# A change to a kernel

A Trainium2 kernel in raw Bass. Each change is traced through the code before it is run; then its result is given, and at the end why.

## The inputs

From the reference program:

~~~python
kernel_name = 'mk_xattn_ffn_d4_seqx_r8_31d0da'
~~~

The reference program's inputs, by name, type and shape:

~~~text
x: float32 [128, 64, 128]
ctx_768: float32 [128, 64, 96]
L0_xattn_Wq: float32 [128, 1024]
L0_xattn_Wk: float32 [96, 1024]
L0_xattn_Wv: float32 [96, 1024]
L0_xattn_Wo: float32 [1024, 128]
L0_xattn_bo: float32 [128]
L0_ffn_shared_w1: float32 [256, 128]
L0_ffn_shared_w2: float32 [128, 256]
L0_ffn_expert_w1: float32 [8, 256, 128]
L0_ffn_expert_w2: float32 [8, 128, 256]
L0_ffn_router_w: float32 [8, 128]
L0_ffn_ln_gamma: float32 [128]
L0_ffn_ln_beta: float32 [128]
L1_xattn_Wq: float32 [128, 128]
L1_xattn_bq: float32 [128]
L1_xattn_Wk: float32 [96, 128]
L1_xattn_bk: float32 [128]
L1_xattn_Wv: float32 [96, 128]
L1_xattn_bv: float32 [128]
L1_xattn_Wo: float32 [128, 128]
L1_xattn_bo: float32 [128]
L1_ffn_w1: float32 [128, 512]
L1_ffn_b1: float32 [512]
L1_ffn_w2: float32 [512, 128]
L1_ffn_b2: float32 [128]
L2_xattn_Wq: float32 [128, 1024]
L2_xattn_Wk: float32 [96, 1024]
L2_xattn_Wv: float32 [96, 1024]
L2_xattn_Wo: float32 [1024, 128]
L2_xattn_bo: float32 [128]
L2_ffn_m1: float32 [128, 64]
L2_ffn_m2: float32 [64, 8, 64]
L2_ffn_mb: float32 [8, 64]
L2_ffn_w1: float32 [128, 8, 64]
L2_ffn_w2: float32 [64, 8, 128]
L2_ffn_b2: float32 [128]
L3_xattn_w_q: float32 [128, 1024]
L3_xattn_w_k: float32 [96, 1024]
L3_xattn_w_v: float32 [96, 1024]
L3_xattn_w_out: float32 [1024, 128]
L3_xattn_b_out: float32 [128]
L3_ffn_gate_w: float32 [8, 128]
L3_ffn_experts_gate_up: float32 [8, 352, 128]
L3_ffn_experts_down: float32 [8, 128, 176]
L3_ffn_shared_gate_w: float32 [352, 128]
L3_ffn_shared_up_w: float32 [352, 128]
L3_ffn_shared_down_w: float32 [128, 352]
L3_ffn_shared_expert_gate_w: float32 [1, 128]
~~~

## The kernel

This version passes the check below. Parts that the changes do not touch are left out, as marked.

~~~python
from contextlib import ExitStack
import numpy as np
import concourse.bass as bass
from concourse import mybir
F32 = mybir.dt.float32
F32R = mybir.dt.float32r
ALU = mybir.AluOpType
ACT = mybir.ActivationFunctionType
AX = mybir.AxisListType
P = 128
D = 128
CTX = 96
SEQ = 64
NT = 64
G = 4
NG = NT // G
GT = G * P
EPS = 1e-5
class Core:
    def __init__(self, nc, ctx, dram):
        self.nc, self.dram = nc, dram
        def sb(name, shape, dt=F32):
            return ctx.enter_context(nc.sbuf_tensor(name, shape, dt))
# ... lines 24 to 33 left out
        self.spacer, self.one = sb("spacer", [P, 1]), sb("one", [P, 1])
# ... lines 35 to 38 left out
        self.psum = ctx.enter_context(nc.psum_tensor("bank", [P, 8, 512], F32))
        self.bank = [self.psum[:, i, :] for i in range(8)]
        self.ahead = Ahead(self, ctx)
class Ahead:
    def __init__(self, c, ctx):
        nc = self.nc = c.nc
        self.dram = c.dram
# ... lines 46 to 50 left out
        def sem(name):
            taken.append(nc.alloc_semaphore(name))
            return taken[-1]
        ctx.callback(lambda: nc.clear_and_free_semaphores(taken))
# ... lines 55 to 67 left out
        def cols(n, rows=P):
# ... lines 69 to 82 left out
    def load_attention(self, sp, tag, loaded):
        for dst, name in ((self.wq, "wq"), (self.wk, "wk"), (self.wv, "wv"), (self.wo, "wo")):
            sp.dma_start(dst, self.dram[tag + name]).then_inc(loaded, 16)
    def load_small(self, sp):
        for dst, name in ((self.order, "first8"), (self.affine, "L0affine"), (self.router0, "L0router"),
                          (self.router3, "L3router")):
            sp.dma_start(dst, self.dram[name]).then_inc(self.small_in, 16)
    def load_narrow(self, sp):
        for name, dst in self.narrow.items():
            sp.dma_start(dst, self.dram["L1" + name]).then_inc(self.narrow_in, 16)
    def load_piecewise(self, sp):
        for name, dst in self.piecewise.items():
            sp.dma_start(dst, self.dram["L1" + name]).then_inc(self.piecewise_in, 16)
    def load_masked(self, sp):
        for name, dst in self.masked.items():
            sp.dma_start(dst, self.dram["L2" + name]).then_inc(self.masked_in, 16)
        sp.dma_start(self.before64, self.dram["before64"]).then_inc(self.masked_in, 16)
    def load_ternary(self, sp):
        for m in range(2):
            sp.dma_start(self.natural[m], self.dram[f"L0w{m + 1}"]).then_inc(self.ternary_in[m], 16)
    def load_experts(self, sp):
        for dst, name in ((self.gate, "L3gate"), (self.up, "L3up"), (self.down, "L3down"), (self.owner, "L3owner")):
            sp.dma_start(dst, self.dram[name]).then_inc(self.experts_in, 16)
    def quantise(self, dve):
# ... lines 107 to 119 left out
        for m, rows in ((0, 18), (1, 9)):
            width = 18 * P // rows
            W, Q = (a.rearrange("p a b -> p (a b)").rearrange("p (r w) -> p r w", r=rows)
# ... lines 123 to 146 left out
def phase(nc, stack):
# ... lines 148 to 152 left out
    def sb(name, shape, dt=F32):
        return stack.enter_context(nc.sbuf_tensor(name, shape, dt))
    def sem(name):
        taken.append(nc.alloc_semaphore(name))
        return taken[-1]
# ... lines 158 to 161 left out
        last = nc.vector.tensor_scalar(c.xh[:, t % G, :], c.x[:, t, :], c.stats[:, t, 0:1], c.rstd[:, t:t + 1],
                                       ALU.subtract, ALU.mult)
# ... lines 164 to 166 left out
        last = nc.scalar.activation(c.xh[:, t % G, :], c.x[:, t, :], ACT.Identity, scale=c.rstd[:, t:t + 1],
                                    bias=c.offset[:, t:t + 1])
# ... lines 169 to 172 left out
        last = nc.tensor.transpose(bank[:, t * P:(t + 1) * P], c.xh[:, t, :], c.ident[:, :])
    last.then_inc(xt_done, 1)
def keep_transposed(nc, act, c, bank, j, slot, xt_done, xT_ready, affine=None):
# ... lines 176 to 203 left out
def product(nc, out, w, x):
    (w_hi, w_lo), (x_hi, x_lo) = w, x
    nc.tensor.matmul(out, w_hi, x_hi, start=True, stop=False)
    if w_lo is not None:
        nc.tensor.matmul(out, w_lo, x_hi, start=False, stop=False)
    return nc.tensor.matmul(out, w_hi, x_lo, start=False, stop=True)
# ... lines 210 to 215 left out
        last = nc.vector.bn_stats(c.bn[:, t, :], c.x[:, i * G + t, :])
# ... lines 217 to 220 left out
        last = nc.vector.bn_aggr(c.group_stats[:, t, :], c.bn[:, t, :])
# ... lines 222 to 224 left out
class TokenScales:
    def __init__(self, c, tag, sb, sem, tiles=(0, NT), twice=False):
# ... lines 227 to 234 left out
    def steps(self, dve):
# ... lines 236 to 258 left out
        def end():
# ... lines 260 to 262 left out
            vector.scalar_tensor_tensor(out=c.offset[:, self.tiles], in0=c.stats[:, self.tiles, 0], scalar=-1.0, in1=r,
                                        op0=ALU.mult, op1=ALU.mult).then_inc(self.ready, 1)
        return [sums, middle, end] if self.twice else [sums, end]
def first_contexts(sp, c, name, ct, ct_in):
    for j in range(2):
        sp.dma_start(ct[j][0:CTX, :], c.dram[name][:, j * GT:(j + 1) * GT]).then_inc(ct_in[j], 16)
def later_contexts(sp, c, name, ct, ct_in, users_done, per_group, extra):
    for j in range(2, NG):
        sp.wait_ge(users_done, (j - 1) * per_group + extra)
        sp.dma_start(ct[j % 2][0:CTX, :], c.dram[name][:, j * GT:(j + 1) * GT]).then_inc(ct_in[j % 2], 16)
def split_context(nc, pool, c, ct, ct_hi, ct_lo, j, slot, turn, ct_in, ct_split):
    pool.wait_ge(ct_in[slot], 16 * (turn + 1))
    nc.gpsimd.tensor_tensor(ct_hi[slot][:, :], ct[slot][:, :], c.one[0:CTX, :].to_broadcast([CTX, GT]), ALU.mult)\
        .then_inc(ct_split, 1)
    pool.wait_ge(ct_split, 2 * j + 1)
    nc.gpsimd.tensor_tensor(ct_lo[slot][:, :], ct[slot][:, :], ct_hi[slot][:, :].bitcast(F32), ALU.subtract)\
        .then_inc(ct_split, 1)
class Rotation:
    FILLS = ("P0", "P1", "T0", "T1", "P2", "P3", "V0", "V1", "V2", "V3")
    def __init__(self, banks):
        self.banks = banks
    def bank(self, step, fill):
        return self.banks[(2 * step + self.FILLS.index(fill)) % 4]
def wide_attention(c, tag, heads, dh, scale):
    nc, dram = c.nc, c.dram
    K, Q, NS = CTX, heads // 4, NG * (heads // 4)
    paired = dh == SEQ
    rows = P if paired else K
    with ExitStack() as st:
        sb, sem0 = phase(nc, st)
# ... lines 293 to 299 stand in the diff
            k_hi, k_lo = (sb(f"wk{n}{tag}", [K, heads * dh], F32R) for n in ("_hi", "_lo"))
        else:
# ... lines 302 to 321 stand in the diff
        max_ready, S_read, exp_done, total_ready, inv_ready, prob_ready = (
            sem(n) for n in ("max_ready", "S_read", "exp_done", "total_ready", "inv_ready", "prob_ready"))
        out_read, x_done, bn_done, stats_done = (sem(n) for n in ("out_read", "x_done", "bn_done", "stats_done"))
        rounds = heads // 4
        scales = TokenScales(c, f"A{tag}", sb, sem, (0, NT) if paired else (4 * G, NT))
        first_scales = None if paired else TokenScales(c, f"AF{tag}", sb, sem, (0, 4 * G))
        next_scales = TokenScales(c, f"AN{tag}", sb, sem, (0, 2 * G), twice=tag == "L0")
        next_at = 12 * Q
        if not paired:
# ... lines 331 to 340 left out
        def per_segment(a):
            return a.unsqueeze(2).to_broadcast([P, 16, SEQ])
        with nc.Block() as block:
            @block.sync
            def _(sp):
                def load_x(q):
                    part = slice(q * NT // 4, (q + 1) * NT // 4)
                    sp.dma_start(c.x[:, part, :], dram["x"][:, part, :]).then_inc(x_in[q], 16)
                if not paired:
                    load_x(0)
                    sp.dma_start(c.ident[:, :], dram["ident"]).then_inc(ident_in, 16)
# ... lines 352 to 358 stand in the diff
                    c.ahead.load_ternary(sp)
                    c.ahead.load_small(sp)
                    c.ahead.load_narrow(sp)
                if tag == "L2":
# ... lines 363 to 376 stand in the diff
                                            per_segment(inv[:, slot, :]), ALU.mult).then_inc(prob_ready, 1)
                def group(i, slot, turn=None):
                    for k in range(Q):
# ... lines 380 to 386 stand in the diff
                    group(2 * j, 0, j)
                group(NG - 1, 1)
                multiply(NS - 1, 1)
            @block.tensor
            def _(pe):
                for always_free, n in ((Veven_kept, 2), (Vodd_kept, 2), (P_kept, 4), (T_kept, 4), (S_read, 1), (out_read, 1)):
                    pe.sem_inc(always_free, n)
                if paired:
                    first_group_given(pe, xh_ready, 1, xt_done, xT_ready, xT_split)
                pe.wait_ge(w_in, 64)
                for r in range(rounds):
                    for u in range(4):
                        h = r * 4 + u
                        if not paired:
                            nc.tensor.matmul(c.bank[2 * r][:, u * K:(u + 1) * K], wq[:, h, :], wk[:, h, :],
                                             start=True, stop=True)
                        last = nc.tensor.matmul(fold_bank[r][0:K, u * D:(u + 1) * D], wv[:, h, :], wo[:, h, :],
                                                start=True, stop=True)
                    last.then_inc(folded, 1)
# ... lines 406 to 417 stand in the diff
                    elif u % 2 == 0:
                        cols = slice((2 * k + u // 2) * P, (2 * k + u // 2 + 1) * P)
                        last = product(nc, out, (q_hi[:, cols], q_lo[:, cols]), x_parts)
                    else:
                        cols = slice((2 * k + u // 2) * P, (2 * k + u // 2 + 1) * P)
# ... lines 423 to 432 stand in the diff
                    for u in range(4):
                        cols = slice((4 * half + u) * P, (4 * half + u + 1) * P)
                        last = nc.tensor.transpose(rot.bank(step, f"T{half}")[:, u * P:(u + 1) * P],
                                                   prob[:, prob_slot, cols], c.ident[:, :])
# ... lines 437 to 446 left out
                def output(n, i, k, v_slot):
                    for s in range(4):
                        h = 2 * (s % 2) + s // 2 if paired else s
                        for u in range(2):
                            for b in range(2):
                                for t in range(2):
                                    last = nc.tensor.matmul(
                                        o_bank[b * SEQ:(b + 1) * SEQ, t, u * D:(u + 1) * D],
                                        probT[t * SEQ:(t + 1) * SEQ, 2 * s + u, b * SEQ:(b + 1) * SEQ],
                                        values[t * SEQ:(t + 1) * SEQ, v_slot, 2 * u + b, h, :],
                                        start=(k == 0 and s == 0 and u == 0), stop=(k == Q - 1 and s == 3 and u == 1),
                                        skip_group_check=True)
                    last.then_inc(O_done, 1)
                def scores(m, i, slot, k):
                    for p in range(2):
                        for t in range(4):
                            for b in range(2):
                                for h in range(2):
                                    tok = slice((2 * t + b) * SEQ, (2 * t + b + 1) * SEQ)
                                    ctx = 4 * (t // 2) + 2 * b + t % 2
                                    ctx = slice(ctx * SEQ, (ctx + 1) * SEQ)
                                    out = s_bank[b * SEQ:(b + 1) * SEQ, h, (4 * p + t) * SEQ:(4 * p + t + 1) * SEQ]
                                    if paired:
                                        hr = slice(h * SEQ, (h + 1) * SEQ)
# ... lines 471 to 477 stand in the diff
                    for k in range(Q):
                        m, step = i * Q + k, slot * Q + k
                        back = (i, k - 2) if k >= 2 else (i - 1, k + Q - 2) if Q > 2 else (i - 1, k)
                        older = k >= 2 or started(i, 1)
# ... lines 482 to 488 stand in the diff
                        projection(m, i, slot, k, 1, step)
                        pe.wait_ge(Veven_kept, 2 * m + 2)
                        pe.wait_ge(Vodd_kept, 2 * m + 2)
                        if older:
                            transposed_probs(n, 0, bstep % 2, step)
                            transposed_probs(n, 1, bstep % 2, step)
# ... lines 495 to 497 left out
                            pe.wait_ge(S_read, m + 1)
                            transpose_group(nc, pe, c, xt_bank, i + 1, xh_ready, xt_done)
# ... lines 500 to 507 stand in the diff
                        pe.wait_ge(P_kept, 4 * m + 7)
                        value(m, slot, k, 2, step)
                        if older:
# ... lines 511 to 518 stand in the diff
                    step = (n + 2) % (2 * Q)
                    pe.wait_ge(Veven_kept, 2 * NS + 2)
                    pe.wait_ge(Vodd_kept, 2 * NS + 2)
                    if n == NS - 1:
                        pe.wait_ge(T_kept, 2 * n + 4)
                        keep_warm(nc, c, rot.bank(step, "T0"), 14)
# ... lines 525 to 531 stand in the diff
                if not paired:
                    first_scales.root(act)
                def keep_folded(r):
                    act.wait_ge(folded, r + 1)
                    hs = slice(r * 4, (r + 1) * 4)
# ... lines 537 to 543 stand in the diff
                    nc.scalar.activation(q_hi[:, :], wq[:, :], ACT.Copy).then_inc(hi_kept, 1)
                    nc.scalar.activation(k_hi[:, :], wk[:, :], ACT.Copy).then_inc(hi_kept, 1)
                keep_folded(0)
                keep_folded(1)
                if paired:
# ... lines 549 to 553 left out
                def keep_projection(m, u, step):
                    act.wait_ge(P_done, 4 * m + u + 1)
                    nc.scalar.activation(proj[:, u, :], rot.bank(step, f"P{u}")[0:rows, :], ACT.Copy,
# ... lines 557 to 563 stand in the diff
                    nc.scalar.activation(probT[:, 4 * half:4 * half + 4, :].rearrange("p s q -> p (s q)"),
                                         rot.bank(step, f"T{half}")[:, :], ACT.Copy).then_inc(T_kept, 1)
                def exponentials(n, prob_slot):
# ... lines 567 to 602 left out
            def _(dve):
# ... lines 604 to 610 left out
                if not paired:
# ... lines 612 to 616 left out
                def keep_rest(r):
                    hs = slice(r * 4, (r + 1) * 4)
                    if not paired:
                        dve.wait_ge(hi_kept, 2 * r + 1)
                        nc.vector.scalar_tensor_tensor(out=A_lo[:, hs, :].rearrange("p h k -> p (h k)"),
                                                       in0=c.bank[2 * r][:, 0:4 * K], scalar=scale,
# ... lines 623 to 631 stand in the diff
                        .then_inc(lo_kept, 1)
                    dve.wait_ge(hi_kept, 2)
                    nc.vector.tensor_tensor(k_lo[:, :], wk[:, :], k_hi[:, :].bitcast(F32), ALU.subtract)\
                        .then_inc(lo_kept, 1)
# ... lines 636 to 643 stand in the diff
                    split_transposed(nc, dve, c, 0, 0, xT_ready, xT_split)
                dve.wait_ge(bo_in, 16)
                def maxima(n, prob_slot):
                    dve.wait_ge(S_done, n + 1)
# ... lines 648 to 652 left out
                def totals(n, prob_slot):
                    dve.wait_ge(exp_done, n + 1)
                    nc.vector.tensor_reduce(total[:, prob_slot, :], segments(prob[:, prob_slot, :]), axis=AX.X,
                                            op=ALU.add).then_inc(total_ready, 1)
                    dve.wait_ge(total_ready, n + 1)
# ... lines 658 to 664 stand in the diff
                    xg = c.x[:, bass.ts(i, G), :].rearrange("p (u t) d -> p t u d", u=2)
                    nc.vector.tensor_tensor(xg, o_bank[:, :, 0:2 * D].rearrange("p t (u d) -> p t u d", u=2), xg, ALU.add)\
                        .then_inc(out_read, 1)
                def finish(i):
                    xg = c.x[:, bass.ts(i, G), :]
                    dve.wait_ge(out_read, i + 2)
                    nc.vector.tensor_tensor(xg, xg, bo[:, :].unsqueeze(1).to_broadcast([P, G, D]), ALU.add)\
# ... lines 672 to 676 left out
                def group(i, slot):
                    for k in range(Q):
# ... lines 679 to 684 stand in the diff
                            scale_steps.pop(0)()
                        if m >= next_at and (m - next_at) % 2 == 0 and next_steps:
# ... lines 687 to 712 left out
def narrow_attention(c, tag, heads, dh, scale):
    nc, dram = c.nc, c.dram
    K, Q, R, W = CTX, 4, 4, dh + 1
    NS = NG * Q
    with ExitStack() as st:
        sb, sem0 = phase(nc, st)
        sem = lambda name: sem0(f"{name}_{tag}")
# ... lines 720 to 724 left out
        ct = [sb(f"nct{s}", [K, GT]) for s in range(2)]
        ct_hi, ct_lo = ([sb(f"nct{n}{s}", [K, GT], F32R) for s in range(2)] for n in ("_hi", "_lo"))
# ... lines 727 to 729 left out
        values = sb("nvalues", [P, 2, G, heads, W])
# ... lines 731 to 740 left out
        ct_in, ct_split, w_split = [sem("ct_in0"), sem("ct_in1")], sem("ct_split"), sem("w_split")
        ones_set, bias_done, bias_ready = sem("ones_set"), sem("bias_done"), sem("bias_ready")
        xh_ready, xt_done, xT_ready, xT_split = sem("xh_ready"), sem("xt_done"), sem("xT_ready"), sem("xT_split")
        Q_done, K_done, V_done, q_kept, k_kept, v_kept, qm_ready = (
            sem(n) for n in ("Q_done", "K_done", "V_done", "q_kept", "k_kept", "v_kept", "qm_ready"))
        S_done, T_done, O_done, T_kept = (sem(n) for n in ("S_done", "T_done", "O_done", "T_kept"))
# ... lines 747 to 751 left out
        scales = TokenScales(c, f"A{tag}", sb, sem)
# ... lines 753 to 762 left out
        with nc.Block() as block:
# ... lines 764 to 770 left out
            def _(pool):
                nc.gpsimd.memset(values[:, :, :, :, :], 1.0).then_inc(ones_set, 1)
                split_context(nc, pool, c, ct, ct_hi, ct_lo, 0, 0, 0, ct_in, ct_split)
                def split_tokens(j, slot):
                    pool.wait_ge(xT_ready, j + 1)
                    nc.gpsimd.tensor_tensor(c.xT_hi[slot][:, :], c.xT[slot][:, :], c.one[:, :].to_broadcast([P, GT]),
                                            ALU.mult).then_inc(xT_split, 1)
                    pool.wait_ge(xT_split, 2 * j + 1)
                    nc.gpsimd.tensor_tensor(c.xT_lo[slot][:, :], c.xT[slot][:, :], c.xT_hi[slot][:, :].bitcast(F32),
                                            ALU.subtract).then_inc(xT_split, 1)
                def mask_queries(j, slot):
                    pool.wait_ge(q_kept, j + 1)
                    for k in range(Q):
                        nc.gpsimd.tensor_tensor(qm[:, slot, k, :], qT[:, :], band_mask[:, k:k + 1].to_broadcast([P, GT]),
                                                ALU.mult).then_inc(qm_ready, 1)
# ... lines 786 to 806 left out
            def _(pe):
# ... lines 808 to 811 left out
                def project_k(j, slot, bank):
                    pe.wait_ge(ct_split, 2 * j + 2)
                    product(nc, bank[:, :], (wk_hi[:, :], wk_lo[:, :]), (ct_hi[slot][:, :], ct_lo[slot][:, :]))\
                        .then_inc(K_done, 1)
                def project_v(slot, bank):
# ... lines 817 to 819 left out
                    last.then_inc(V_done, 1)
# ... lines 821 to 826 left out
                def scores(k, slot):
                    for j in range(2):
                        for t in range(G):
                            for b in range(2):
                                tok = slice((2 * t + b) * SEQ, (2 * t + b + 1) * SEQ)
                                ctx = 4 * (t // 2) + 2 * b + t % 2
                                ctx = slice(ctx * SEQ, (ctx + 1) * SEQ)
                                for r in range(2):
                                    band = slice((2 * (k // 2) + r) * 32, (2 * (k // 2) + r + 1) * 32)
# ... lines 836 to 839 left out
                    last.then_inc(S_done, 1)
                def output(k, slot):
                    for r in range(2):
                        for j in range(2):
                            for u in range(2):
                                for b in range(2):
                                    for t in range(2):
                                        head = head_of(k, r, j)
                                        col = (u * heads + head) * W
                                        last = nc.tensor.matmul(o_bank[b * SEQ:(b + 1) * SEQ, t, col:col + W],
                                                                probT[t * SEQ:(t + 1) * SEQ, 4 * r + 2 * j + u,
                                                                      b * SEQ:(b + 1) * SEQ],
                                                                values[t * SEQ:(t + 1) * SEQ, slot, 2 * u + b, head, :],
                                                                start=True, stop=True)
                    last.then_inc(O_done, 1)
# ... lines 855 to 949 left out
            def _(act):
# ... lines 951 to 960 left out
                def keep_v(j, slot, bank):
                    act.wait_ge(V_done, j + 1)
# ... lines 963 to 1012 left out
            def _(dve):
# ... lines 1014 to 1023 left out
                def softmax(n, k):
                    slot = k % 2
                    dve.wait_ge(S_done, n + 1)
# ... lines 1027 to 1072 left out
        self.engine, self.sem, self.base, self.per, self.n = engine, sem, i * per, per, 0
# ... lines 1074 to 1079 left out
class Experts:
    def __init__(self, c, tag, E, F, gated, paired, router_width, chain_length, norm_twice=False):
        self.norm_twice = norm_twice
        self.c, self.tag, self.E, self.F, self.gated, self.paired = c, tag, E, F, gated, paired
# ... lines 1084 to 1089 left out
    def run(self, load_weights, prepare_dve, prepare_pe, prepare_act, route, weights, weights_at, affine, row_scale):
        c, tag, E, F, gated, R = self.c, self.tag, self.E, self.F, self.gated, self.R
        nc = c.nc
        C = self.C = self.first_chunk(E - 1) + 2
# ... lines 1094 to 1096 left out
        sb, sem = self.sb, self.sem
# ... lines 1098 to 1111 left out
        part = sb(f"part{tag}", [P, 2, G, D])
# ... lines 1113 to 1118 left out
        with nc.Block() as block:
# ... lines 1120 to 1134 left out
            def _(pe):
# ... lines 1136 to 1140 left out
                def output(i, ex):
                    n = self.first_chunk(ex)
                    pe.wait_ge(h_ready, i * C + n + 2 + NB)
                    behind = 1 if E % 2 and ex == 0 else NY
                    pe.wait_ge(Y_read, i * E + ex - behind + 1 + NY)
                    for t in range(G):
                        for j in range(2):
                            last = nc.tensor.matmul(y_bank[ex % NY][:, t * D:(t + 1) * D],
                                                    h[:, (n + j) % NH, t * P:(t + 1) * P],
                                                    W2[:, 2 * ex + j, :], start=(t == 0 and j == 0),
                                                    stop=(t == G - 1 and j == 1), skip_group_check=True)
                    last.then_inc(Y_done, 1)
# ... lines 1153 to 1291 left out
def ternary_moe(c):
    nc, dram = c.nc, c.dram
    E = 9
    x = Experts(c, "M0", E, P, False, False, 8, 10, norm_twice=True)
    with ExitStack() as st:
        x.sb, sem0 = phase(nc, st)
        x.sem = sem = lambda name: sem0(f"{name}_M0")
        sb = x.sb
# ... lines 1300 to 1338 left out
def gated_moe(c):
    nc, dram = c.nc, c.dram
    C, F, R, LAG, SLOTS = 14, 126, 9, 4, 5
    with ExitStack() as st:
        sb, sem0 = phase(nc, st)
        sem = lambda name: sem0(f"{name}_M3")
# ... lines 1345 to 1351 left out
        raw = c.ahead.gate, c.ahead.up, c.ahead.down
# ... lines 1353 to 1362 left out
        gate_bank, up_bank, g_bank, yT_bank, bank = c.bank[0:2], c.bank[2:4], c.bank[4:6], c.bank[6], c.bank[7]
        hi_kept, lo_kept, down_kept, owner_kept, gates_zero = (
            sem(n) for n in ("hi_kept", "lo_kept", "down_kept", "owner_kept", "gates_zero"))
# ... lines 1366 to 1373 left out
        scales = TokenScales(c, "M3", sb, sem)
# ... lines 1375 to 1379 left out
        with nc.Block() as block:
# ... lines 1381 to 1563 left out
            def _(dve):
                def keep_lo(first, end):
                    for k in range(first, end):
                        m, part = lo_order[k][0], pieces[lo_order[k][1]]
# ... lines 1568 to 1649 left out
def piecewise_ffn(c):
    nc, dram = c.nc, c.dram
    N, LAG = 4, 3
    with ExitStack() as st:
        sb, sem0 = phase(nc, st)
        sem = lambda name: sem0(f"{name}_P1")
# ... lines 1656 to 1659 left out
        rest, G0, G1, part, h = (sb(n, [P, N, GT]) for n in ("prest", "pG0", "pG1", "ppart", "ph"))
        four = sb("pfour", [P, P])
        y, y_grid = sb("py", [P, G, D]), sb("py_grid", [P, G, D])
# ... lines 1663 to 1676 left out
        with nc.Block() as block:
# ... lines 1678 to 1688 left out
            def _(pe):
# ... lines 1690 to 1709 left out
                def output(i, n, slot):
                    pe.wait_ge(h_ready, i * N + n + 3)
                    if n == 0:
                        pe.wait_ge(out_read, i + 1)
                    for t in range(G):
                        last = nc.tensor.matmul(o_bank[slot][:, t * D:(t + 1) * D], h[:, n, t * P:(t + 1) * P],
                                                w2[:, n, :], start=(t == 0 and n == 0),
                                                stop=(t == G - 1 and n == N - 1), skip_group_check=True)
                    last.then_inc(O_done, 1)
# ... lines 1719 to 1794 left out
            def _(dve):
# ... lines 1796 to 1808 left out
                def weighted(i, n):
                    dve.wait_ge(rest_ready, i * N + n + 1)
                    dve.wait_ge(diff_ready, i * N + n + 1)
                    nc.vector.tensor_tensor(part[:, n, :], rest[:, n, :], G1[:, n, :], ALU.mult).then_inc(part_ready, 1)
# ... lines 1813 to 1817 left out
                def add_bias(i, slot):
# ... lines 1819 to 1821 left out
                    nc.vector.tensor_tensor(y[:, :, :], o_bank[slot][:, :].rearrange("p (t d) -> p t d", t=G),
                                            b2[:, :].unsqueeze(1).to_broadcast([P, G, D]), ALU.add).then_inc(out_read, 1)
# ... lines 1824 to 1856 left out
def masked_ffn(c):
    nc, dram = c.nc, c.dram
    DL, F, PARTS = 64, 512, 8
    with ExitStack() as st:
        sb, sem0 = phase(nc, st)
        sem = lambda name: sem0(f"{name}_K2")
        m1, m2, w1, w2, b2 = (c.ahead.masked[n] for n in ("m1", "m2", "w1", "w2", "b2"))
        triangle, earlier = c.ahead.before64, sb("earlier", [P, P], F32R)
# ... lines 1865 to 1886 left out
        with nc.Block() as block:
# ... lines 1888 to 1905 left out
            def _(pe):
# ... lines 1907 to 1926 left out
                def turn(i, t):
# ... lines 1928 to 1944 left out
                def output(i, t):
                    pe.wait_ge(chosen_ready, i * G + t + 3)
                    if t == 0:
                        pe.wait_ge(sum_done, i + 1)
                    for f in range(4):
                        last = nc.tensor.matmul(o_bank[:, t * D:(t + 1) * D], chosenT[:, t % 2, f * P:(f + 1) * P],
                                                w2[:, f, :], start=(t == 0 and f == 0), stop=(t == G - 1 and f == 3),
                                                skip_group_check=True)
                    last.then_inc(Y_done, 1)
# ... lines 1954 to 2072 left out
def store_stream(c):
    nc = c.nc
    with ExitStack() as st:
        _, sem = phase(nc, st)
        stored = sem("stored")
        with nc.Block() as block:
            @block.sync
            def _(sp):
                for q in range(4):
                    s = slice(q * NT // 4, (q + 1) * NT // 4)
                    sp.dma_start(c.dram["out"][:, s, :], c.x[:, s, :]).then_inc(stored, 16)
                sp.wait_ge(stored, 64)
ATTENTIONS = {
    "L0": dict(heads=8, dh=128, scale=128.0 ** -0.5),
    "L1": dict(heads=16, dh=8, scale=8.0 ** -0.5),
    "L2": dict(heads=16, dh=64, scale=64.0 ** -0.5),
    "L3": dict(heads=16, dh=64, scale=64.0 ** -0.5),
}
FFNS = {"L0": ternary_moe, "L1": piecewise_ffn, "L2": masked_ffn, "L3": gated_moe}
def build(nc, dram, only=None):
    with ExitStack() as ctx:
        c = Core(nc, ctx, dram)
# ... lines 2095 to 2099 left out
        if only not in (None, "fL3"):
            store_stream(c)
def lay_out(inp):
    a = {k: np.asarray(v) for k, v in inp.items()}
    o = {
        "x": a["x"].reshape(NT, P, D).transpose(1, 0, 2),
# ... lines 2106 to 2111 stand in the diff
        h, dh = cfg["heads"], cfg["dh"]
        o[f"{layer}bo"] = np.broadcast_to(bo, (P, D))
        if layer == "L1":
            o["L1wq"], o["L1wk"], o["L1wv"], o["L1wo"] = wq, wk, wv, wo
            o["L1bq"], o["L1bk"] = a["L1_xattn_bq"][:, None], a["L1_xattn_bk"][:, None]
            o["L1bv"] = np.broadcast_to(a["L1_xattn_bv"][:, None], (P, P))
            o["L1mask"] = np.tile(np.repeat(np.eye(4, dtype=np.float32) * np.float32(cfg["scale"]), dh, axis=0), (4, 1))
            continue
        o[f"{layer}wq"] = wq if dh == SEQ else wq.reshape(-1, h, dh).transpose(2, 1, 0)
        o[f"{layer}wk"] = wk if dh == SEQ else wk.reshape(-1, h, dh).transpose(2, 1, 0)
        o[f"{layer}wv"] = wv.reshape(-1, h, dh).transpose(2, 1, 0)
        o[f"{layer}wo"] = wo.reshape(h, dh, D).transpose(1, 0, 2)
    w1 = np.concatenate([a["L0_ffn_shared_w1"][None], a["L0_ffn_expert_w1"]])
    w2 = np.concatenate([a["L0_ffn_shared_w2"][None], a["L0_ffn_expert_w2"]])
    o["L0w1"] = w1.reshape(18, P, D).transpose(1, 0, 2)
    o["L0w2"] = w2.transpose(1, 0, 2).reshape(D, 18, P)
    o["L0router"] = a["L0_ffn_router_w"].T
    o["L0affine"] = np.stack([a["L0_ffn_ln_gamma"], a["L0_ffn_ln_beta"]], 1)
# ... lines 2130 to 2141 left out
    def chunks(shared, routed):
        rows = np.concatenate([shared, routed.reshape(-1, D)])
# ... lines 2144 to 2154 left out
def kernel(**inputs):
# ... lines 2156 to 2159 left out
    dram = {n: nc.dram_tensor(f"in_{n}", v.shape, F32, kind="ExternalInput").ap() for n, v in arrays.items()}
    dram["out"] = nc.dram_tensor("out", (P, NT, D), F32, kind="ExternalOutput").ap()
# ... lines 2162 to 2164 left out
~~~

## The check

Each version is built for the chip and then run in the instruction-level simulator with its race detector on. The run must end, and the outputs must be finite and agree with the reference within bounds. A version can fail by a data race, a semaphore race, a deadlock, NaN or inf, wrong values, a read of memory that it has not written, or a refusal by the build. The simulator fills memory that was never written with NaN and refuses most reads of bytes that still belong to an earlier tile.

## Change 1, to the kernel above

~~~diff
--- before.py
+++ after.py
@@ -293,7 +293,7 @@
         sem = lambda name: sem0(f"{name}_{tag}")
         if not paired:
             wv, wo = sb(f"wv{tag}", [dh, heads, K]), sb(f"wo{tag}", [dh, heads, D])
-        M_hi, M_lo = (sb(f"M{n}{tag}", [K, heads, D], F32R) for n in ("_hi", "_lo"))
+        M1, M2, M3 = (sb(f"M{n}{tag}", [P, heads, D], F32R) for n in (1, 2, 3))
         if paired:
             wv, wo, wq, wk = c.ahead.wv, c.ahead.wo, c.ahead.wq, c.ahead.wk
             q_hi, q_lo = (sb(f"wq{n}{tag}", [D, heads * dh], F32R) for n in ("_hi", "_lo"))
@@ -302,20 +302,23 @@
             wq, wk = sb(f"wq{tag}", [dh, heads, D]), sb(f"wk{tag}", [dh, heads, K])
             A_hi, A_lo = (sb(f"A{n}{tag}", [P, heads, K], F32R) for n in ("_hi", "_lo"))
         bo = sb(f"bo{tag}", [P, D])
-        ct = [sb(f"ct{s}{tag}", [K, GT]) for s in range(2)]
-        ct_hi, ct_lo = ([sb(f"ct{n}{s}{tag}", [K, GT], F32R) for s in range(2)] for n in ("_hi", "_lo"))
+        raw = [[sb(f"ct{n}{s}{tag}", [P, cols]) for n, cols in (("A", GT), ("B", GT), ("C", P))] for s in range(2)]
+        T1, T2 = ([sb(f"T{n}{s}{tag}", [P, GT], F32R) for s in range(2)] for n in (1, 2))
+        T3 = [sb(f"T3{s}{tag}", [P, P], F32R) for s in range(2)]
+        ct_lo = [sb(f"ct_lo{s}{tag}", [K, GT], F32R) for s in range(2)] if paired else None
         proj = sb(f"proj{tag}", [rows, 4, GT])
-        values = sb(f"values{tag}", [P, 4, 4, 4, D])
+        values = sb(f"values{tag}", [P, 3, 4, 4, D])
         prob = sb(f"prob{tag}", [P, 2, 4 * 4 * SEQ])
         probT = sb(f"probT{tag}", [P, 8, P])
         neg_max, total, inv = (sb(f"{n}{tag}", [P, 2, 16]) for n in ("neg_max", "total", "inv"))
         rot = Rotation(c.bank[4:8])
         s_bank, o_bank = c.psum[:, 0:2, :], c.psum[:, 2:4, :]
         xt_bank = c.bank[0]
-        fold_bank = (c.bank[1], c.bank[2], c.bank[3], c.bank[7]) if paired else (c.bank[1], c.bank[3])
+        fold_bank = c.bank[0:4] if paired else (c.bank[1], c.bank[3])
+        parts = 6 if paired else 5
         w_in = (c.ahead.L2_in if tag == "L2" else c.ahead.L3_in) if paired else sem("w_in")
         bo_in, ct_in, ct_split = sem("bo_in"), [sem("ct_in0"), sem("ct_in1")], sem("ct_split")
-        folded, hi_kept, lo_kept = sem("folded"), sem("hi_kept"), sem("lo_kept")
+        folded, hi_kept, lo_kept, stack_kept = sem("folded"), sem("hi_kept"), sem("lo_kept"), sem("stack_kept")
         xh_ready, xt_done, xT_ready, xT_split = sem("xh_ready"), sem("xt_done"), sem("xT_ready"), sem("xT_split")
         P_done, V_done, S_done, T_done, O_done = (sem(n) for n in ("P_done", "V_done", "S_done", "T_done", "O_done"))
         P_kept, Veven_kept, Vodd_kept, T_kept = (sem(n) for n in ("P_kept", "Veven_kept", "Vodd_kept", "T_kept"))
@@ -352,7 +355,12 @@
                     for dst, name in ((wv[:, :, :], "wv"), (wo[:, :, :], "wo"), (wq[:, :, :], "wq"), (wk[:, :, :], "wk")):
                         sp.dma_start(dst, dram[tag + name]).then_inc(w_in, 16)
                 sp.dma_start(bo[:, :], dram[f"{tag}bo"]).then_inc(bo_in, 16)
-                first_contexts(sp, c, "ctxP", ct, ct_in)
+                def load_context(j):
+                    for dst, name in zip(raw[j % 2], ("ctxA", "ctxB", "ctxC")):
+                        cols = dst.shape[1]
+                        sp.dma_start(dst[:, :], dram[name][:, j * cols:(j + 1) * cols]).then_inc(ct_in[j % 2], 16)
+                load_context(0)
+                load_context(1)
                 if tag == "L0":
                     for q in range(1, 4):
                         load_x(q)
@@ -363,14 +371,29 @@
                     c.ahead.load_masked(sp)
                 if tag == "L3":
                     c.ahead.load_experts(sp)
-                later_contexts(sp, c, "ctxP", ct, ct_in, S_done, Q, 0)
+                for j in range(2, NG):
+                    sp.wait_ge(S_done, (j - 1) * Q)
+                    load_context(j)
             @block.gpsimd
             def _(pool):
                 if not paired:
                     nc.gpsimd.memset(c.one[:, :], 1.0).then_inc(one_set, 1)
                     pool.wait_ge(one_set, 1)
-                for j in range(2):
-                    split_context(nc, pool, c, ct, ct_hi, ct_lo, j, j, 0, ct_in, ct_split)
+                def stack_context(j, slot):
+                    A, B, C = raw[slot]
+                    pool.wait_ge(ct_in[slot], 48 * (j // 2 + 1))
+                    for part, high in ((A, T1[slot]), (B, T2[slot]), (C, T3[slot])):
+                        nc.gpsimd.tensor_tensor(high[:, :], part[:, :], c.one[:, :].to_broadcast([P, part.shape[1]]), ALU.mult)\
+                            .then_inc(ct_split, 1)
+                    pool.wait_ge(ct_split, parts * j + 3)
+                    if paired:
+                        nc.gpsimd.tensor_tensor(ct_lo[slot][:, :], A[0:K, :], T1[slot][0:K, :].bitcast(F32), ALU.subtract)\
+                            .then_inc(ct_split, 1)
+                    for part, high, rows in ((A, T1[slot], slice(96, P)), (B, T2[slot], slice(64, P))):
+                        nc.gpsimd.tensor_tensor(high[rows, :], part[rows, :], high[rows, :].bitcast(F32), ALU.subtract)\
+                            .then_inc(ct_split, 1)
+                stack_context(0, 0)
+                stack_context(1, 1)
                 def multiply(n, slot):
                     pool.wait_ge(inv_ready, n + 1)
                     nc.gpsimd.tensor_tensor(segments(prob[:, slot, :]), segments(prob[:, slot, :]),
@@ -380,7 +403,7 @@
                         if k or started(i, 1):
                             multiply(i * Q + k - 1, (slot * Q + k - 1) % 2)
                         if k == 1 and turn is not None:
-                            split_context(nc, pool, c, ct, ct_hi, ct_lo, i + 1, 1 - slot, turn, ct_in, ct_split)
+                            stack_context(i + 1, 1 - slot)
                 group(0, 0)
                 for j in range(1, NG // 2):
                     group(2 * j - 1, 1, j)
@@ -406,12 +429,13 @@
                 if paired:
                     pe.wait_ge(lo_kept, 2)
                 else:
-                    pe.wait_ge(lo_kept, 2 * rounds)
+                    pe.wait_ge(lo_kept, rounds)
+                    pe.wait_ge(stack_kept, rounds)
                     pe.wait_ge(ident_in, 16)
                     transpose_group(nc, pe, c, xt_bank, 0, xh_ready, xt_done)
                 def projection(m, i, slot, k, u, step):
                     x_parts = c.xT_hi[slot][:, :], c.xT_lo[slot][:, :]
-                    ct_parts = ct_hi[slot][:, :], ct_lo[slot][:, :]
+                    ct_parts = (T1[slot][0:K, :], ct_lo[slot][:, :]) if paired else None
                     out = rot.bank(step, f"P{u}")[0:rows, :]
                     if not paired:
                         last = product(nc, out, (A_hi[:, 4 * k + u, :], A_lo[:, 4 * k + u, :]), x_parts)
@@ -423,10 +447,18 @@
                         last = product(nc, out, (k_hi[:, cols], k_lo[:, cols]), ct_parts)
                     last.then_inc(P_done, 1)
                 def value(m, slot, k, u, step):
+                    heads_of = slice(4 * k, 4 * k + 4)
                     tok = slice(u * P, (u + 1) * P)
-                    weights = tuple(M[:, 4 * k:4 * k + 4, :].rearrange("p h d -> p (h d)") for M in (M_hi, M_lo))
-                    product(nc, rot.bank(step, f"V{u}")[:, :], (ct_hi[slot][:, tok], ct_lo[slot][:, tok]), weights)\
-                        .then_inc(V_done, 1)
+                    for n, (tokens, weights) in enumerate(((T1, M1), (T2, M2))):
+                        nc.tensor.matmul(rot.bank(step, f"V{u}")[:, :], tokens[slot][:, tok],
+                                         weights[:, heads_of, :].rearrange("p h d -> p (h d)"), start=(n == 0), stop=False,
+                                         skip_group_check=True)
+                def values_rest(slot, k, step):
+                    for u in range(4):
+                        band = slice(32 * u, 32 * u + 32)
+                        nc.tensor.matmul(rot.bank(step, f"V{u}")[:, :], T3[slot][band, :],
+                                         M3[band, 4 * k:4 * k + 4, :].rearrange("p h d -> p (h d)"), start=False, stop=True,
+                                         skip_group_check=True).then_inc(V_done, 1)
                 def transposed_probs(n, half, prob_slot, step):
                     if half == 0:
                         pe.wait_ge(prob_ready, n + 1)
@@ -471,7 +503,7 @@
                                         last = nc.tensor.matmul(out, proj[hr, 2 * p, tok], proj[hr, 2 * p + 1, ctx],
                                                                 start=True, stop=True)
                                     else:
-                                        last = nc.tensor.matmul(out, proj[:, 2 * h + p, tok], ct[slot][:, ctx],
+                                        last = nc.tensor.matmul(out, proj[:, 2 * h + p, tok], raw[slot][0][0:K, ctx],
                                                                 start=True, stop=True)
                     last.then_inc(S_done, 1)
                 def group(i, slot):
@@ -482,7 +514,7 @@
                         n, bstep = back[0] * Q + back[1], (step - 2) % (2 * Q)
                         if k == 0:
                             pe.wait_ge(xT_split, 2 * i + 2)
-                            pe.wait_ge(ct_split, 2 * i + 2)
+                            pe.wait_ge(ct_split, parts * (i + 1))
                         pe.wait_ge(Veven_kept, 2 * m + 1)
                         projection(m, i, slot, k, 0, step)
                         pe.wait_ge(Vodd_kept, 2 * m + 1)
@@ -500,8 +532,8 @@
                         pe.wait_ge(P_kept, 4 * m + 6)
                         projection(m, i, slot, k, 3, step)
                         pe.wait_ge(T_kept, 2 * m + 1)
-                        if m == 0 and paired:
-                            pe.wait_ge(lo_kept, 6)
+                        if paired and i == 0:
+                            pe.wait_ge(stack_kept, max(2, k + 1) if k < 2 else 4)
                         value(m, slot, k, 0, step)
                         pe.wait_ge(T_kept, 2 * m + 2)
                         value(m, slot, k, 1, step)
@@ -511,8 +543,9 @@
                             wait_for_output(n, *back)
                         wait_for_scores(m, i, k)
                         value(m, slot, k, 3, step)
+                        values_rest(slot, k, step)
                         if older:
-                            output(n, back[0], back[1], bstep % 4)
+                            output(n, back[0], back[1], n % 3)
                         scores(m, i, slot, k)
                 straight(group)
                 for n in (NS - 2, NS - 1):
@@ -525,7 +558,7 @@
                     transposed_probs(n, 0, n % 2, step)
                     transposed_probs(n, 1, n % 2, step)
                     wait_for_output(n, n // Q, n % Q)
-                    output(n, n // Q, n % Q, n % 4)
+                    output(n, n // Q, n % Q, n % 3)
                 keep_warm(nc, c, rot.bank(NS + 1, "T0"), 15)
             @block.scalar
             def _(act):
@@ -537,7 +570,7 @@
                     if not paired:
                         nc.scalar.activation(A_hi[:, hs, :], c.bank[2 * r][:, 0:4 * K].rearrange("p (h k) -> p h k", h=4),
                                              ACT.Copy, scale=scale).then_inc(hi_kept, 1)
-                    nc.scalar.activation(M_hi[:, hs, :], fold_bank[r][0:K, :].rearrange("p (h d) -> p h d", h=4),
+                    nc.scalar.activation(M1[0:K, hs, :], fold_bank[r][0:K, :].rearrange("p (h d) -> p h d", h=4),
                                          ACT.Copy).then_inc(hi_kept, 1)
                 if paired:
                     act.wait_ge(w_in, 64)
@@ -557,7 +590,7 @@
                                          scale=scale if paired and u % 2 == 0 else 1.0).then_inc(P_kept, 1)
                 def keep_value(m, u, step):
                     act.wait_ge(V_done, 4 * m + u + 1)
-                    nc.scalar.activation(values[:, step % 4, u, :, :].rearrange("p h d -> p (h d)"),
+                    nc.scalar.activation(values[:, m % 3, u, :, :].rearrange("p h d -> p (h d)"),
                                          rot.bank(step, f"V{u}")[:, :], ACT.Copy).then_inc(Veven_kept, 1)
                 def keep_probs(n, half, step):
                     act.wait_ge(T_done, 2 * n + half + 1)
@@ -623,9 +656,17 @@
                                                        in1=A_hi[:, hs, :].bitcast(F32).rearrange("p h k -> p (h k)"),
                                                        op0=ALU.mult, op1=ALU.subtract).then_inc(lo_kept, 1)
                     dve.wait_ge(hi_kept, r + 3 if paired else 2 * r + 2)
-                    nc.vector.tensor_tensor(M_lo[:, hs, :].rearrange("p h d -> p (h d)"), fold_bank[r][0:K, :],
-                                            M_hi[:, hs, :].bitcast(F32).rearrange("p h d -> p (h d)"), ALU.subtract)\
-                        .then_inc(lo_kept, 1)
+                    def flat(M, rows):
+                        return M[rows, hs, :].rearrange("p h d -> p (h d)")
+                    for M, to, rows in ((M1, slice(96, P), slice(0, 32)), (M2, slice(64, 96), slice(32, 64)),
+                                        (M2, slice(96, P), slice(64, 96))):
+                        nc.vector.tensor_copy(flat(M, to), fold_bank[r][rows, :])
+                    nc.vector.tensor_tensor(flat(M2, slice(0, 64)), fold_bank[r][0:64, :],
+                                            flat(M1, slice(0, 64)).bitcast(F32), ALU.subtract)
+                    for u in range(4):
+                        last = nc.vector.tensor_tensor(flat(M3, slice(32 * u, 32 * u + 32)), fold_bank[r][64:96, :],
+                                                       flat(M1, slice(64, 96)).bitcast(F32), ALU.subtract)
+                    last.then_inc(stack_kept, 1)
                 if paired:
                     dve.wait_ge(hi_kept, 1)
                     nc.vector.tensor_tensor(q_lo[:, :], wq[:, :], q_hi[:, :].bitcast(F32), ALU.subtract)\
@@ -636,8 +677,6 @@
                 keep_rest(0)
                 keep_rest(1)
                 if paired:
-                    keep_rest(2)
-                    keep_rest(3)
                     for scale_step in scale_steps:
                         scale_step()
                 else:
@@ -658,7 +697,7 @@
                     nc.vector.reciprocal(inv[:, prob_slot, :], total[:, prob_slot, :]).then_inc(inv_ready, 1)
                 def keep_value(m, u, step):
                     dve.wait_ge(V_done, 4 * m + u + 1)
-                    nc.vector.tensor_copy(values[:, step % 4, u, :, :].rearrange("p h d -> p (h d)"),
+                    nc.vector.tensor_copy(values[:, m % 3, u, :, :].rearrange("p h d -> p (h d)"),
                                           rot.bank(step, f"V{u}")[:, :]).then_inc(Vodd_kept, 1)
                 def add_output(i):
                     dve.wait_ge(O_done, (i + 1) * Q)
@@ -679,6 +718,8 @@
                         m, step = i * Q + k, slot * Q + k
                         if k or started(i, 1):
                             maxima(m - 1, (step - 1) % 2)
+                        if paired and i == 0 and k in (1, 2):
+                            keep_rest(k + 1)
                         if not paired and m < 4:
                             stats_of_loaded(4 + 3 * m, 7 + 3 * m)
                         if not paired and m in (3, 5):
@@ -2106,6 +2147,9 @@
         "ctxP": a["ctx_768"].reshape(NG * 2, 2, 2, SEQ, CTX).transpose(0, 2, 1, 3, 4).reshape(NT * P, CTX).T,
         "ident": np.eye(P, dtype=np.float32),
     }
+    o["ctxA"] = np.concatenate([o["ctxP"], o["ctxP"][0:32]])
+    o["ctxB"] = np.concatenate([o["ctxP"][0:64], o["ctxP"][32:96]])
+    o["ctxC"] = o["ctxP"][64:96].reshape(32, NG, 4, P).transpose(2, 0, 1, 3).reshape(P, NG * P)
     names = {"L0": "Wq Wk Wv Wo bo", "L1": "Wq Wk Wv Wo bo", "L2": "Wq Wk Wv Wo bo", "L3": "w_q w_k w_v w_out b_out"}
     for layer, cfg in ATTENTIONS.items():
         wq, wk, wv, wo, bo = (a[f"{layer}_xattn_{n}"] for n in names[layer].split())
~~~

### Trace

1. The diff, hunk by hunk.
- 293: `M_hi, M_lo` [96, heads, 128] become `M1, M2, M3` [128, heads, 128] F32R.
- 302: `ct, ct_hi, ct_lo` become `raw` (A, B, C), `T1, T2, T3` and a paired-only `ct_lo`; `values` drops from 4 slots to 3; paired `fold_bank` becomes banks 0 to 3; new `parts` (6 or 5) and `stack_kept`.
- 352, 363: three DMAs per context on `ct_in[j % 2]`; `stack_context` replaces `split_context` on GpSimd, counting on `ct_split`.
- 380: the in-loop split becomes `stack_context(i + 1, 1 - slot)`.
- 406: the unpaired TensorE waits become `lo_kept >= rounds`, `stack_kept >= rounds`; `ct_parts` uses `T1[0:K]`.
- 423: `value` is two matmuls without increment; new `values_rest` has four 32-row matmuls on `V_done`.
- 471, 482: scores read `raw[slot][0][0:K]`; the `ct_split` wait is `parts * (i + 1)`.
- 500, 511, 525: `stack_kept` waits in group 0; `values_rest` after `value(..., 3, ...)`; output slot `n % 3`.
- 537, 557, 658: the fold goes to `M1[0:K]`; `keep_value` writes slot `m % 3`.
- 623: `keep_rest` fills M1 to M3 by three copies and five subtractions.
- 636, 679: `keep_rest(2)`, `(3)` move into group 0 at k = 1, 2.
- 2106: host arrays `ctxA`, `ctxB`, `ctxC`.

2. Is `parts` the number of increments of `stack_context`? The first loop gives 3, the `ct_lo` subtraction 1 if paired, the last loop 2: 6 paired, 5 unpaired. `pool.wait_ge(ct_split, parts * j + 3)` is 3, 9 and 93 for paired j = 0, 1, 15, and stands before all subtractions. TensorE waits for 6, 12 and 96. The `ct_lo` subtraction reads `T1[0:96]` while the next instruction writes `T1[96:128]`: disjoint rows.

3. DMA counts: three transfers of 16 per context, so `48 * (j // 2 + 1)` is 48 for j = 0, 1 and 384 for j = 14, 15, always the full total issued on that slot. The reload for j follows `S_done >= (j - 1) * Q`, the last scores of group j - 2, which read `raw[slot][0]` and came after TensorE's `ct_split` wait for that group. Both readers of `raw` are therefore finished.

4. Does the stacked product equal the old one? With c the context and M the fold: T1·M1 gives c_hi·M_hi over rows 0 to 95 plus c_lo[0:32]·M[0:32]. T2·M2 gives c_hi[0:64]·M_lo[0:64], then c_lo[32:64]·M[32:64] and c_lo[64:96]·M[64:96], since `ctxB[64:128]` is `ctxP[32:96]`. `ctxC` row 32u + r, column 128j + p is `ctxP[64 + r]` at token 512j + 128u + p, so band u of T3 against M3 adds c_hi[64:96]·M_lo[64:96] for token block u. All three terms are present, and every row of M1, M2 and M3 has a writer.

5. Partition starts in `keep_rest`. The copies move between starts 0, 32, 64 and 96. The subtractions take one PSUM input and one SBUF input, both starting at 0 or both at 64. The Trainium skill, in "VectorE: DVE Perf Modes", ties the refusal and the hang to two SBUF inputs with different starts, which these are not. Whether the builder accepts an output on another quadrant than its inputs is not shown in the printed lines.

6. PSUM fills. With `bank(step, fill) = (2 * step + index) % 4`, step 0 has P0, P1 on rotation banks 0, 1; T0, T1 on 2, 3; P2, P3 on 0, 1; V0, V1 on 2, 3; V2, V3 on 0, 1. The four V fills are four distinct banks, so the four row bands of `values_rest` write different banks. Each bank is opened by `start=(n == 0)`, and no other matmul opens it before `values_rest`. Row and column positions follow the operands: rows 32u in both `T3` and `M3`.

7. Can the later `V_done` close a cycle? All four increments of step m now come after `wait_for_output(n)` and `wait_for_scores(m)`, where V0 to V2 used to signal before them. If ScalarE or VectorE ran a `keep_value(m, ...)` ahead of the work those two waits need, both engines would stall. The bodies of both waits and the order of the ScalarE and VectorE loops are left out; the printed lines show no such cycle.

8. Three slots for `values`. `keep_value(m)` writes slot m % 3, last used by m - 3. `output(n)` runs at step m with n = m - 2: for Q = 2, i = 1, k = 0 gives m = 2, back = (0, 0), n = 0; for Q = 4, k = 0, i = 1 gives m = 4, back = (0, 2), n = 2. So `output(m - 3)` is issued in step m - 1, before `values_rest` of step m. The Trainium skill, in "TensorE: Matmul & The Clock Gate", states that matmuls start and end in program order, so `V_done >= 4m + u + 1` follows those reads. `output(m - 2)`, concurrent with `keep_value(m)`, reads slot (m + 1) % 3. At the end m = 63 writes slot 0 while n = 61 reads slot 1; the tail reads slots 2 and 0.

9. Paired `fold_bank` is now banks 0 to 3, which are also `s_bank`, `o_bank` and `xt_bank` (bank 0). Is any overwritten before `keep_rest` reads it? The `stack_kept` wait is 2, 2, 4, 4 for k = 0 to 3. `scores` of m = 0 writes banks 0 and 1 after the value 2, so folds 0 and 1 are read. The first `output` (banks 2, 3) is at k = 2, after the value 4. Fold 0 into bank 0 follows `first_group_given`, whose body is not printed.

10. Is the value 4 reachable? VectorE runs `keep_rest(2)` at k = 1 after `maxima(0)` and `keep_rest(3)` at k = 2 after `maxima(1)`, which needs `S_done >= 2`. TensorE gives that at the end of k = 1, before its wait for 4 at k = 2. The waits `hi_kept >= 5` and `6` need ScalarE's `keep_folded(2)` and `(3)`, expected in the omitted lines 549 to 553. `value` at k reads heads 4k to 4k + 3, covered by 2, 2, 4, 4.

11. The removed waits. `lo_kept` now totals 2 in both forms: q_lo and k_lo when paired, two `A_lo` when not, matching `2` and `rounds` = 2. The single increment on the last subtraction of `keep_rest` follows seven earlier VectorE writes to disjoint rows on an in-order queue; each reads only PSUM and `M1[0:96]`, guarded by `hi_kept`. That wait also keeps ScalarE off the same bank.

12. Space per partition, paired. M grows from 16 KiB to 24 KiB (+8192 B). Context buffers were 6 × 2048 = 12288 B; now `raw` 9216, T1 and T2 8192, T3 1024, `ct_lo` 4096, total 22528 (+10240 B). `values` falls by 8192 B. Net +10240 B; the full total cannot be formed because the allocations of `Core` and `Ahead` are left out.

13. Weighing. No printed line yields a certain fault. The riskiest new access is the write of `values[:, m % 3]`, closed by `wait_ge(V_done, 4 * m + u + 1)`, whose increment now sits in `values_rest` behind `output(m - 3)`. The open risks lie in unseen lines: a wait cycle from the later `V_done` (step 7), the 10 KiB of growth, and the shifted-quadrant outputs. The forecast is a pass.

Verdict before the run: it passes the check (chance of passing: 62 in 100).

### Result

The version failed with a data race.

~~~text
RaceCondition: Serialization hazard (Pool instruction with Q7 core 0 reading SBUF partitions 96-111 then Pool instruction with Q7 core 2 reading SBUF partitions 96-111): the earlier instruction is Pool instruction #10 and engine Pool is only synchronized with Pool instructions through #9 when the current instruction issues; two Q7 cores both reading, or both writing, the same 16 SBUF partitions at the same time can corrupt data and hang the Pool engine (seen on trn2 hardware). Make the Pool engine wait for the earlier instruction's completion before it issues the current one.
Earlier instruction:
I-148 :  PL TensorTensor wait:S[ct_split_L0]>=3 out=[dt.float32r@T10L0_set+49152:[[512, 32], [1, 512]]] in=[dt.float32@ctA0L0_set+49152:[[512, 32], [1, 512]], dt.float32@T10L0_set+49152:[[512, 32], [1, 512]]] op=AluOpType.subtract  update:S[ct_split_L0]++1
Current instruction:
I-149 :  PL TensorTensor out=[dt.float32r@T20L0_set+32768:[[512, 64], [1, 512]]] in=[dt.float32@ctB0L0_set+32768:[[512, 64], [1, 512]], dt.float32@T20L0_set+32768:[[512, 64], [1, 512]]] op=AluOpType.subtract  update:S[ct_split_L0]++1
~~~

## Trying a fix

The message counts Q7 cores from an operand's start partition. I-148 subtracts on `slice(96, P)`, so core 0 reads partitions 96-111. I-149 subtracts on `slice(64, P)`, so core 2 reads them (64 + 2 × 16 = 96). The last wait before both, `ct_split >= 3`, counts the three copies. The change's loop over these two row slices set this off. The same slip has two more forms: paired, core 4 of the `ct_lo` subtraction and core 0 of the second share 64-79; afterwards, the next `stack_context` or `multiply` starts at partition 0 while the second subtraction may run. A repair needs completion waits after both subtractions, at `parts * (j + 1) - 1` and `parts * (j + 1)`. Placed inside `stack_context`, they cover every call and every successor.

~~~diff
--- before.py
+++ after.py
@@ -390,7 +390,8 @@
                         nc.gpsimd.tensor_tensor(ct_lo[slot][:, :], A[0:K, :], T1[slot][0:K, :].bitcast(F32), ALU.subtract)\
                             .then_inc(ct_split, 1)
-                    for part, high, rows in ((A, T1[slot], slice(96, P)), (B, T2[slot], slice(64, P))):
+                    for n, (part, high, rows) in enumerate(((A, T1[slot], slice(96, P)), (B, T2[slot], slice(64, P)))):
                         nc.gpsimd.tensor_tensor(high[rows, :], part[rows, :], high[rows, :].bitcast(F32), ALU.subtract)\
                             .then_inc(ct_split, 1)
+                        pool.wait_ge(ct_split, parts * (j + 1) - 1 + n)
                 stack_context(0, 0)
                 stack_context(1, 1)
~~~

For j = 0 the waits are 4 and 5 unpaired, 5 and 6 paired, each the exact total issued so far, so neither can block for ever. Every change of start partition to one that overlaps is now behind a completion. No space or other count moves. A later fault may have been hidden: the reuse of bank 0 for a fold, the shifted VectorE outputs, or a cycle from the later `V_done`. The patch itself is near certain; those risks lower the chance. Chance of passing: 66 in 100.

The patched version passed the check.

The run confirms that the repaired `stack_context` passes the check; the patched version was not run on a chip. The patch cures the fault with two completion waits. It gives up the overlap of the two subtractions, and of the second one with the next Pool instruction. No run tested the closing wait or the paired pair alone. The forecast's "Every change of start partition" holds for `stack_context`; other Pool code is partly left out.

## Why change 1 failed

The message's rule covers two Q7 cores both reading, or both writing, the same 16 partitions, even in different tensors. The Trainium skill, in "GPSIMD Engine Reference", agrees that consecutive Pool instructions are no barrier between cores. The old `split_context` always started at partition 0, so each partition kept its core. On trn2 such meetings have been seen to corrupt data and hang the engine; whether they happen depends on timing.

The trace in hindsight. Step 2 stopped short. It counted the increments correctly, tested one neighbouring pair, and closed with "disjoint rows". That pair exists only when paired. No step visited the pair inside the last loop, which the unpaired L0 runs first.

The trace took no account of start partitions between GpSimd instructions; step 5 examined them for VectorE only.

Step 13, "No printed line yields a certain fault", is false, and so is its "The open risks lie in unseen lines": both subtractions and the lack of a wait between them are printed. Step 3 says that the last scores of group j - 2 read `raw[slot][0]`; that holds only when unpaired, since the paired scores read `proj`. Its conclusion stands, as TensorE's `ct_split` wait covers the GpSimd reads. The end of step 8, m = 63, holds only for Q = 4: L0 has Q = 2 and ends at m = 31, which writes slot 1 while n = 29 reads slot 2 and the tail reads slots 0 and 1, so its conclusion stands. Of the open risks of step 13, none failed the patched version in the check: it was built with the extra 10 KiB and the shifted-quadrant outputs, and its run ended without a wait cycle.

To carry over. When a change gives GpSimd compute instructions different start partitions, or removes a wait between such instructions, compare each with every Pool instruction that may still be running when it issues, not only the adjacent one, and do the same for the instructions that follow the new block: if the partition ranges overlap and the start partitions differ, look for a wait on the earlier instruction's completion, even where the tensors are different.
